# A change to a kernel

A Trainium2 kernel in raw Bass. Each change is traced through the code before it is run; then its result is given, and at the end why.

## The inputs

From the reference program:

~~~python
kernel_name = 'mk_adaln_attn_ffn_d1_seqx_r4_ac83b5'
~~~

The reference program's inputs, by name, type and shape:

~~~text
x: float32 [2, 1024, 256]
cond_8: float32 [2, 8]
L0_cond_W_base: float32 [256, 256]
L0_cond_b_base: float32 [256]
L0_cond_As: float32 [8, 16, 256]
L0_cond_Bs: float32 [8, 256, 16]
L0_attn_in_proj_w: float32 [1024, 256]
L0_attn_out_proj_w: float32 [256, 512]
L0_attn_conv_w_f: float32 [512, 4]
L0_attn_conv_b_f: float32 [512]
L0_attn_x_proj_w_f: float32 [48, 512]
L0_attn_dt_proj_w_f: float32 [512, 16]
L0_attn_dt_proj_b_f: float32 [512]
L0_attn_A_log_f: float32 [512, 16]
L0_attn_D_f: float32 [512]
L0_attn_conv_w_r: float32 [512, 4]
L0_attn_conv_b_r: float32 [512]
L0_attn_x_proj_w_r: float32 [48, 512]
L0_attn_dt_proj_w_r: float32 [512, 16]
L0_attn_dt_proj_b_r: float32 [512]
L0_attn_A_log_r: float32 [512, 16]
L0_attn_D_r: float32 [512]
L0_cond2_weight: float32 [8, 256, 256]
L0_cond2_mask: float32 [256, 256]
L0_cond2_bias: float32 [256]
L0_ffn_Wg: float32 [256, 8]
L0_ffn_bg: float32 [8]
L0_ffn_W1: float32 [8, 256, 1024]
L0_ffn_W2: float32 [8, 1024, 256]
L0_ffn_W3: float32 [8, 256, 1024]
~~~

## The kernel

This version passes the check below. Parts that the changes do not touch are left out, as marked.

~~~python
from contextlib import ExitStack
import numpy as np
import concourse.bass as bass
from concourse import mybir
F = mybir.dt.float32
I32 = mybir.dt.int32
U32 = mybir.dt.uint32
ALU = mybir.AluOpType
ACT = mybir.ActivationFunctionType
AX = mybir.AxisListType
NB, T, C = 2, 1024, 256
DI, NS, RK, KC = 512, 16, 16, 4
XD = RK + 2 * NS
E, H = 8, 1024
NTT = NB * T // 128
NT = (2 * NB * T + E * 127) // 128
PAD = KC - 1
NQ, NA = 2 * NB, 2 * NTT
FLIP, STRIDE = 6, 3
TPB = T // 128
# ... lines 21 to 24 left out
def at(q, s):
    return q * SL + s
# ... lines 27 to 41 left out
GATE_AT = {at(1, 44): (0, 1, 0), at(1, 45): (0, 1, 1), at(1, 49): (0, 1, 2), at(1, 50): (0, 1, 3),
           at(2, 3): (0, 0, 0), at(2, 4): (0, 0, 1), at(2, 8): (0, 0, 2), at(2, 9): (0, 0, 3),
           at(3, 30): (1, 1, 0), at(3, 31): (1, 1, 1), at(3, 35): (1, 1, 2), at(3, 36): (1, 1, 3)}
GATES = list(GATE_AT.values())
LATE_AT = {at(2, 57): 0, at(2, 61): 1, at(3, 6): 2, at(3, 10): 3}
YG_AT = {g + 3: x for g, x in GATE_AT.items() if g + 3 < NU}
XT_AT = {at(1, 56): (0, 1), at(2, 15): (0, 0), at(3, 42): (1, 1), at(3, 55): (1, 0)}
XT_NO = {(0, 1): 2, (0, 0): 3, (1, 1): 4, (1, 0): 5}
OUT_AT = {at(1, 55): (0, 1, 0), at(1, 56): (0, 1, 1), at(2, 14): (0, 0, 0), at(2, 15): (0, 0, 1),
          at(3, 41): (1, 1, 0), at(3, 42): (1, 1, 1)}
TILE_AT = {at(2, 49): (0, 4), at(2, 53): (0, 5), at(2, 62): (0, 6), at(3, 2): (0, 7),
           at(3, 11): (0, 0), at(3, 15): (0, 1), at(3, 19): (0, 2), at(3, 23): (0, 3),
# ... lines 54 to 59 stand in the diff
    return sum(flipped(k) for k in range(i + 1))
def plain(i):
    return i + 1 - flips(i)
def swapped(i):
    return i + 1 < NU and flipped(i + 1)
NF = (15 - FLIP) // STRIDE + 1
DU_AT = {16 * g + 1 + j: (g, j) for g in range(1, 16) for j in range(2)}
ROWS_AT = {max(at(q_, 32 * h_), 16 * (1 - q_ - h_)) + 3: (q_, h_) for q_ in range(NQ) for h_ in range(2)}
def kept_turned(q):
    return q % 2 == 0
# ... lines 70 to 76 stand in the diff
    ctx = ExitStack()
    with ctx:
        def sb(name, shape, dt=F):
            return ctx.enter_context(nc.sbuf_tensor(name, shape, dt))
        def sem(name):
            return ctx.enter_context(nc.semaphore("s_" + name))
        class Arena:
            def __init__(self, tensor):
                self.tensor, self.at = tensor, 0
# ... lines 86 to 98 left out
        PS = Y + [DU, U] + DE + P2
        X_dram = nc.dram_tensor("X_scratch", (NB * T, C), F, kind="Internal").ap()
        bc_dram = nc.dram_tensor("bc_scratch", (NB * 2, 2 * NS, T), F, kind="Internal").ap()
        arena = sb("arena", [128, 43 * T + 8 * PAD + T + 64])
        am = Arena(arena)
        X = [am.view(2, T) for _ in range(NB)]
        xp = am.view(4, T + 2 * PAD)
        xc = [am.view(4, T) for _ in range(2)]
        dt, ya = am.view(KD, TH), am.view(4, T)
        sc1, cdiag = am.view(2, TH), am.view(2, 4, 128)
        ring = am.view(NR, 2, 2, TH)
        hh, hc = am.view(NH, 2, TH), am.view(NP, 2, TH)
        duA, duT, uT = am.view(2, TH), am.view(4, 256), am.view(4, 256)
# ... lines 112 to 118 stand in the diff
        first = Arena(ring.rearrange("p a b n t -> p (a b n t)"))
        asm, bst, bss, wbT = first.view(C), first.view(C), first.view(NB, C), first.view(2, C)
        ident = sb("ident", [128, 128])
        wrep = sb("wrep", [128, NB])
        wmT = sb("wmT", [128, NB, 2, C])
        bb = sb("bb", [128, 2])
        ipT = sb("ipT", [128, 2, 2 * DI])
        opT = sb("opT", [128, 4, C])
        flip = sb("flip", [128, 128])[:, :]
        cw = flip[:, 0:8 * KC].rearrange("p (a m k) -> p a m k", a=2, m=4)
        cb = sb("cb", [128, 2, 4])
        xpT = sb("xpT", [128, 2, 4, XD])
        dtT = sb("dtT", [RK, 2, DI])
        dtb = sb("dtb", [128, 2, 4])
        An = sb("An", [128, 2, 4, NS])
        wg = sb("wg", [128, 2, E])
# ... lines 135 to 141 stand in the diff
        mi = sb("mi", [128, NTT, E], U32)
        warmed = sb("warmed", [128, 1])
        ones_r, bias2, bgr = rows[:, 0:128], rows[:, 128:128 + C], rows[:, 128 + C:128 + C + E]
# ... lines 145 to 150 stand in the diff
        w1, w3 = af.view(NW, 2, H), af.view(NW, 2, H)
        w2 = af.view(NW, 8, C)
        xi = af.view(3, C)
        xw = af.view(2, C)
        xsT = af.view(2, 2, 128)
        sg = af.view(2, 512)
        hT = af.view(2, 8, 128)
        yo = af.view(3, C)
        oh, pt = af.view(2, NTT, E), af.view(2, NTT, E)
        mm, cs, pa = (af.view(E, NTT) for _ in range(3))
        idxf, wt = af.view(NTT, 2), af.view(2, NTT)
# ... lines 162 to 164 left out
        posf, lof, hif = af.view(2, NTT), af.view(NA), af.view(NA)
        posi, loi, hii = (af.view(NA).bitcast(I32) for _ in range(3))
        tli = af.view(E).bitcast(I32)
        eid, tok, dest = (af.view(NT).bitcast(I32) for _ in range(3))
        hot, hit, rhs = af.view(NA, 128), af.view(NA, NT), af.view(NA, 2, NT)
        inv, tokf, desf = af.view(2, NT), af.view(NT), af.view(NT)
        lx = af.view(4, 2 * C)
        l_w0, l_x0, l_ip, l_w, l_w2c, l_x, l_rc = (sem("l_" + n) for n in ("w0", "x0", "ip", "w", "w2c", "x", "rc"))
        l_late = sem("l_late")
        l_dump, l_bc = sem("l_dump"), sem("l_bc")
        l_dt = sem("l_dt")
        l_cd, l_D = [sem(f"l_cd{k}") for k in range(2)], sem("l_D")
        l_ring = [sem(f"l_ring{k}") for k in range(NR)]
        l_st = [sem(f"l_st{k}") for k in range(2 + 4)]
        l_lx = [sem(f"l_lx{k}") for k in range(4)]
        l_w13 = [sem(f"l_w13_{k}") for k in range(NW)]
        l_w2 = [sem(f"l_w2_{k}") for k in range(NW)]
        l_xi = [sem(f"l_xi{k}") for k in range(3)]
        l_add = sem("l_add")
        W0, W1, WX, WL = 4 * 16, 8 * 16, 2 * 16, 4 * 16
        full = [sem(f"full{p}") for p in range(8)]
        freed = [sem(f"freed{p}") for p in range(8)]
        dv_bss, pe_wm, dv_wm, dv_An, ac_A, gp_dz, gp_pad, gp_dw = (
            sem(n) for n in ("bss", "pwm", "wm", "An", "A", "dz", "pad", "gdw"))
        ac_cv0, dv_cv, ac_xc, ac_sp, ac_se, ac_ln, gp_dt = (
            sem(n) for n in ("cv0", "cv", "xc", "sp", "se", "ln", "dt"))
        ac_dA, dv_du, gp_du, dv_u, gp_u, dv_sA, dv_sB, ac_hl, gp_hc, pe_y = (
            sem(n) for n in ("dA", "du", "gdu", "u", "gu_", "sA", "sB", "hl", "hc", "y"))
        dv_hc, dv_hl = sem("dhc"), sem("dhl")
        ac_dc = sem("dc")
        dv_dt, gp_u0 = sem("ddt"), sem("gu0")
        gp_ei, ac_rw = sem("gei"), sem("arw")
        pe_last = sem("ylast")
        pe_D, ac_ev = (sem(n) for n in ("D", "ev"))
        ac_yT, pe_back = sem("yT"), sem("back")
# ... lines 200 to 206 stand in the diff
        def whole(t):
            return t[tuple(slice(None) for _ in t.shape)]
        def unit(i):
            q, s = divmod(i, SL)
            return q, s // 32, s // 16 % 2, s % 16
        def width_at(q, th, m):
# ... lines 213 to 222 left out
        def cols_of(q, th):
            return slice(th * TH, th * TH + TH) if q % 2 == 0 else slice(T - th * TH - TH, T - th * TH)
        def nth_sum(q, th, m):
            return 8 * q + 4 * th + m + 1
        def odd_sum(q, th, m):
            return 8 * (q // 2) + 4 * th + m + 1
        def has_x(e, q, m, h):
            if q == 0 and h == 0:
                e.wait_ge(ac_xc, m + 1)
# ... lines 232 to 238 stand in the diff
            e.wait_ge(full[p], k)
            return p
        def is_read(e, name):
            p, k = place[name]
            e.wait_ge(freed[p], k)
        blk = ctx.enter_context(nc.Block())
        @blk.tensor
        def _(e):
            def take(name, banks):
                p = min(banks, key=lambda c: taken[c])
                taken[p] = len(place) + 1
                if turns[p]:
                    e.wait_ge(freed[p], turns[p])
                turns[p] += 1
                place[name] = (p, turns[p])
                return p
            def is_free(name):
                p, k = place[name]
                e.wait_ge(freed[p], k)
            early, both_side = [2, 3, 4, 5, 6, 7], [6, 7]
            def x1(b, h, m, banks):
# ... lines 260 to 265 left out
                t.then_inc(full[p], 1)
            def in_proj(b, m, h, banks):
# ... lines 268 to 273 left out
                t.then_inc(full[p], 1)
            def x_rows(q, h, banks, ks=(0, 1, 2, 3)):
# ... lines 276 to 282 left out
                if ks[-1] == 3:
                    t.then_inc(full[p], 1)
            def conv(q, m, h, ks, banks):
# ... lines 286 to 295 left out
                if ks[-1] == KC - 1:
                    t.then_inc(full[p], 1)
            def step_width(q, th, m, banks):
                is_free(("xd", q, th))
                p = take(("dt", q, th, m), banks)
                e.matmul(PS[p][:, :], dtT[:, q % 2, m * 128:m * 128 + 128], xd[0:RK, HB[th]], start=True,
                         stop=True).then_inc(full[p], 1)
            def second_weight(b, g):
# ... lines 304 to 311 left out
                if g == E - 1:
                    t.then_inc(full[p], 1)
            def gate(b, h, m, banks):
# ... lines 315 to 318 left out
                t.then_inc(full[p], 1)
            def out_block(b, h, mo, banks, ks=(0, 1, 2, 3)):
# ... lines 321 to 323 left out
                for k in ks:
                    if (b, h) == (1, 0):
                        e.wait_ge(dv_lg, k + 1)
# ... lines 327 to 330 left out
                if ks[-1] == 3:
                    t.then_inc(full[p], 1)
            def last_out(mo, k, whole_now):
                p = place["o", 1, 0, mo][0]
                e.wait_ge(dv_lg, 4 if whole_now else 3)
                t = e.matmul(PS[p][:, :], opT[:, k, mo * 128:mo * 128 + 128], ya[:, k, HB[0]], start=False,
                             stop=whole_now)
                if whole_now:
                    t.then_inc(full[p], 1)
            def tile(b, i, banks):
                cols = slice(i * 128, i * 128 + 128)
                for m in range(2):
                    is_free(("o", b, i // 4, m))
                if (b, i) == (0, 4):
                    is_free(("wb", NB - 1))
                p = take(("x2", b, i), banks)
                for k in range(2):
                    e.matmul(PS[p][:, 0:C], X[b][:, k, cols], wbot[:, b, k, :], start=(k == 0), stop=False)
                e.matmul(PS[p][:, 0:C], ones_r, bias2, start=False, stop=True)
# ... lines 350 to 368 stand in the diff
                    e.wait_ge(ac_yT, nth_sum(qe, the, 2 * pre + j))
                    for part in QUARTERS:
                        t = e.transpose(Y[j][:, part], ya[:, 2 * pre + j, cols_of(qe, the)][:, part], ident[:, :])
                    t.then_inc(pe_back, 1)
            def add_blocks(q, th, j, src, stop):
                if not turned(q, th):
                    return e.matmul(Y[j][:, :], ident[:, :], src, start=False, stop=stop)
                for part in QUARTERS:
                    t = e.matmul(Y[j][:, part], src[:, part], ident[:, :], start=False, stop=stop, is_transpose=True,
# ... lines 378 to 386 left out
            def first_sum(i, j):
                q, th, pr, n = unit(i)
                m = 2 * pr + j
                if i >= 16:
# ... lines 391 to 395 left out
                    else:
                        e.wait_ge(dv_lg, 2 * pre + j + 1)
# ... lines 398 to 406 left out
            def add(i):
# ... lines 408 to 418 left out
                if i == NU - 1:
                    e.matmul(Y[1][:, :], ident[:, :], hc[:, i % NP, 1, :], start=False, stop=True).then_inc(pe_last, 1)
                    e.wait_ge(dv_hc, owned(i))
                    e.matmul(Y[0][:, :], ident[:, :], hc[:, i % NP, 0, :], start=False, stop=True).then_inc(pe_y, 1)
# ... lines 423 to 438 left out
            e.wait_ge(dv_wm, NB)
# ... lines 440 to 456 left out
            e.wait_ge(l_late, WL)
            early_turns.extend(turns)
            taken[:] = [0] * 8
            for p in range(2):
                e.wait_ge(freed[p], turns[p])
            def side_work(i):
                side = both_side
# ... lines 464 to 477 left out
                if i in IN_AT:
                    in_proj(*IN_AT[i], side)
                if i in GATE_AT:
                    gate(*GATE_AT[i], side)
                if i in LATE_AT:
                    gate(1, 0, LATE_AT[i], side)
                if i in OUT_AT:
                    out_block(*OUT_AT[i], side, (0, 1))
                if i - 1 in OUT_AT:
                    out_block(*OUT_AT[i - 1], side, (2, 3))
# ... lines 488 to 496 stand in the diff
                cols = slice(i * 128, i * 128 + 128)
                p = take(("x2", 1, i), [2, 3, 6, 7])
                for k in range(2):
                    e.matmul(PS[p][:, 0:C], X[1][:, k, cols], wbot[:, 1, k, :], start=(k == 0), stop=False)
                e.matmul(PS[p][:, 0:C], ones_r, bias2, start=False, stop=True)
                for k in range(2):
                    t = e.transpose(PS[p][:, C + k * 128:C + k * 128 + 128], X[1][:, k, cols], ident[:, :])
                t.then_inc(full[p], 1)
# ... lines 505 to 531 left out
            for i in range(NU + LAG):
# ... lines 533 to 543 left out
                    out_block(1, 0, 1, both_side, (0, 1))
                if i >= LAG:
                    add(i - LAG)
            for mo in range(2):
                last_out(mo, 3, False)
            for mo in range(2):
                last_out(mo, 2, True)
# ... lines 551 to 580 stand in the diff
            e.wait_ge(l_rc, 16)
            e.matmul(PS[1][:, 0:128], ones, mf, start=True, stop=True).then_inc(pe_rx, 1)
# ... lines 583 to 591 stand in the diff
                    e.wait_ge(dv_rt, RT[f"hot{c // 8}"])
# ... lines 593 to 598 stand in the diff
                if i:
                    e.wait_ge(ac_xT, i)
                else:
                    e.wait_ge(dv_rt, RT["inv"])
                for k in range(2):
                    t = e.transpose(PS[4][:, k * 128:k * 128 + 128], xw[:, i % 2, k * 128:k * 128 + 128], ident[:, :])
# ... lines 605 to 638 left out
        def _(e):
# ... lines 640 to 644 left out
            def x1(b, h):
                for m in range(2):
# ... lines 647 to 649 left out
                    e.activation(X[b][:, m, HB[h]], PS[p][:, :], ACT.Identity, bias=bb[:, m:m + 1]).then_inc(freed[p], 1)
            def in_proj(b, m, h):
# ... lines 652 to 655 left out
                e.activation(xp[:, m, PAD + h * 512:PAD + h * 512 + 512], PS[p][:, :], ACT.Copy).then_inc(freed[p], 1)
            def first_conv(m):
                is_read(e, ("in", 0, m, 0))
                e.activation(xc[0][:, m, HB[0]], xp[:, m, 0:TH], ACT.Identity, bias=cb[:, 0, m:m + 1],
                             scale=cw[:, 0, m, 0:1]).then_inc(ac_cv0, 1)
            def first_silu(m):
                e.wait_ge(dv_cv, 3 * (m + 1))
                e.activation(xc[0][:, m, HB[0]], xc[0][:, m, HB[0]], ACT.Silu).then_inc(ac_xc, 1)
            def silu(q, m, h):
# ... lines 665 to 671 left out
                e.activation(xc[q % 2][:, m, HB[1 - h if q % 2 else h]], x, ACT.Silu,
                             bias=cb[:, q % 2, m:m + 1]).then_inc(freed[p], 1)
            def x_rows(q, h):
# ... lines 675 to 680 left out
                e.activation(xd[:, HB[h]], PS[p][0:XD, :], ACT.Copy).then_inc(freed[p], 1)
            def step_width(q, th, m):
# ... lines 683 to 688 left out
                bias = dtb[:, q % 2, m:m + 1]
                e.activation(dt[:, width_at(q, th, m), :], PS[p][:, :], ACT.Relu, bias=bias).then_inc(ac_sp, 1)
                if k >= 2:
                    width_is_whole(e, k - 2)
                e.activation(sc1[:, m % 2, :], PS[p][:, :], ACT.Abs, bias=bias).then_inc(freed[p], 1)
            def step_exp(q, th, pr):
                logs_too()
                for j in range(2):
                    is_read(e, ("dt", q, th, 2 * pr + j))
                    e.activation(sc1[:, j, :], sc1[:, j, :], ACT.Exp, scale=-1.0).then_inc(ac_se, 1)
            def first_ln():
                e.wait_ge(ac_se, 2)
                for j in (1, 0):
                    e.activation(sc1[:, j, :], sc1[:, j, :], ACT.Ln, bias=1.0).then_inc(ac_ln, 1)
            def step_ln(q, th, pr):
                logs_too()
                for j in range(2):
                    k = 8 * q + 4 * th + 2 * pr + j
                    e.wait_ge(ac_se, k + 1)
                    e.activation(sc1[:, j, :], sc1[:, j, :], ACT.Ln, bias=1.0).then_inc(ac_ln, 1)
            def gate(b, h, m):
                p = is_full(e, ("z", b, h, m))
                loaded[0] = "silu"
                if (b, h) == (1, 0):
                    e.activation(zl[m], PS[p][:, :], ACT.Silu).then_inc(freed[p], 1)
                else:
                    e.activation(PS[p][:, :], PS[p][:, :], ACT.Silu).then_inc(ac_z, 1)
            def keep_turned(i):
                if i in DU_AT:
                    g, j = DU_AT[i]
                    e.wait_ge(pe_dT, 2 * (g - 1) + j + 1)
                    e.activation(duT[:, :, j * 128:j * 128 + 128], DE[i % 2].rearrange("p (k d) -> p k d", k=4),
                                 ACT.Copy).then_inc(ac_kept, 1)
                else:
                    qr, h = ROWS_AT[i]
                    e.wait_ge(pe_bT, 2 * qr + h + 1)
                    e.activation(bT[:, qr % 2, h, :, :],
                                 DE[i % 2][:, 0:4 * XD].rearrange("p (k r) -> p k r", k=4)[:, :, RK + FLIP:RK + NS:STRIDE],
                                 ACT.Copy).then_inc(ac_kept, 1)
                e.wait_ge(ac_kept, sum(k in t for t in (DU_AT, ROWS_AT) for k in range(i + 1)))
            def decay(i):
# ... lines 730 to 752 left out
                if n == 0 and i:
                    e.wait_ge(gp_du, i // 16 + 1)
                    e.wait_ge(dv_u, plain(i - 1))
                    e.activation(DU[:, :], duA[:, 0, :], ACT.Copy).then_inc(ac_dc, 1)
# ... lines 757 to 764 left out
            def keep_last(i):
# ... lines 766 to 768 left out
                e.activation(hlast[:, 2 * pr + j:2 * pr + 2, n], hh[:, i % NH, j:2, TH - 1], ACT.Copy).then_inc(ac_hl, 1)
            def evac_turned(i):
                q, th, pr, n = unit(i)
                e.wait_ge(pe_y, i + 1)
                if q == 0 and th == 0:
                    is_full(e, ("wb", NB - 1))
                elif q == 2:
                    for mo in range(2):
                        is_full(e, ("o", 0, 0, mo))
                for j in range(2):
                    e.activation(ya[:, 2 * pr + j, cols_of(q, th)], Y[j][:, :], ACT.Copy).then_inc(ac_yT, 1)
            def evac(i):
                q, th, pr, n = unit(i)
                for j in range(2):
# ... lines 783 to 801 stand in the diff
            for m in range(2):
                is_full(e, ("x1", 0, m, 0))
            p = place["x1", 0, 0, 0][0]
            e.activation(X[0][:, 0, HB[0]], PS[p][:, :], ACT.Identity, bias=bb[:, 0:1]).then_inc(freed[p], 1)
            e.wait_ge(l_w, W1)
            e.wait_ge(l_dump, 16)
# ... lines 808 to 819 left out
            for i in range(NU):
# ... lines 821 to 846 left out
                if i - 2 in X1_AT and X1_AT[i - 2][2]:
                    x1(*X1_AT[i - 2][:2])
                if i - 2 in IN_AT:
                    in_proj(*IN_AT[i - 2])
                if i - 2 in GATE_AT and i - 1 not in GATE_AT:
                    for g in (i - 3, i - 2):
                        if g in GATE_AT:
                            gate(*GATE_AT[g])
                if i - 2 in LATE_AT:
# ... lines 856 to 876 stand in the diff
            def xT(i):
                e.wait_ge(pe_tx, i + 1)
                if i >= 2:
                    e.wait_ge(pe_gu, 4 * (i - 2) + 4)
                e.activation(xsT[:, i % 2, :, :].rearrange("p k t -> p (k t)"), PS[4][:, 0:C], ACT.Copy).then_inc(ac_xT, 1)
            def silu_gu(i, c):
# ... lines 883 to 886 left out
            def y_out(i):
# ... lines 888 to 890 left out
                e.activation(yo[:, i % 3, :], PS[7][:, 0:C], ACT.Copy).then_inc(ac_yo, 1)
# ... lines 892 to 901 left out
        def _(e):
            def first_conv(m, k):
# ... lines 904 to 908 left out
                e.scalar_tensor_tensor(acc, xp[:, m, k:k + TH], cw[:, 0, m, k:k + 1], acc, ALU.mult,
                                       ALU.add).then_inc(dv_cv, 1)
            def second_weights(b):
                p = is_full(e, ("wb", b))
                e.tensor_tensor(wbot[:, b, :, :].rearrange("p k o -> p (k o)"), X[1][:, 0, 0:512], PS[p][:, :],
                                ALU.mult).then_inc(freed[p], 1)
            def first_du():
                width_is_whole(e, 0)
                has_x(e, 0, 0, 0)
                e.tensor_tensor(DU[:, :], dt[:, 0, :], xc[0][:, 0, HB[0]], ALU.mult).then_inc(dv_du, 1)
            def u(i):
# ... lines 920 to 929 left out
                e.tensor_tensor(U[:, :], DU[:, :], ring[:, turn % NR, 0, i % 2, :], ALU.mult).then_inc(dv_u, 1)
            def second_scan(i):
# ... lines 932 to 943 left out
                e.tensor_tensor_scan(h[:, 1, :], decay, x, hlast[:, 2 * pr + 1, n:n + 1] if th else 0.0, ALU.mult,
                                     ALU.add).then_inc(dv_sA, 1)
            def first_scan(i):
# ... lines 947 to 955 left out
                e.tensor_tensor_scan(U[:, :] if own(i) else h[:, 0, :], h[:, 0, :], U[:, :],
                                     hlast[:, 2 * pr, n:n + 1] if th else 0.0, ALU.mult, ALU.add).then_inc(dv_sB, 1)
            def own_product(i):
# ... lines 959 to 966 left out
                e.tensor_tensor(hc[:, i % NP, 0, :], U[:, :], ring[:, turn % NR, 1, i % 2, :], ALU.mult).then_inc(dv_hc, 1)
            def gated(b, h, m):
# ... lines 969 to 971 left out
                e.tensor_tensor(ya[:, m, HB[h]], ya[:, m, HB[h]], PS[p][:, :], ALU.mult).then_inc(freed[p], 1)
            def last_gated(m):
                if m == 3:
                    e.wait_ge(pe_last, 1)
                else:
                    e.wait_ge(pe_y, at(3, 32 + 16 * (m // 2) + 16))
                is_read(e, ("z", 1, 0, m))
                e.tensor_tensor(ya[:, m, HB[0]], Y[m % 2][:, ::-1], zl[m], ALU.mult).then_inc(dv_lg, 1)
            def out_block(b, h, mo):
                p = is_full(e, ("o", b, h, mo))
# ... lines 982 to 988 stand in the diff
                    e.wait_ge(l_st[st], 32 * (TILE_NO[b, i] // 2))
# ... lines 990 to 996 stand in the diff
                e.max_index(mi[:, tt, :], mx[:, tt, :], PS[p][:, 0:E]).then_inc(freed[p], 1)
            def small_work(i):
                if i == 0:
                    second_weights(1)
                if i in YG_AT:
                    gated(*YG_AT[i])
                if i - 2 in OUT_AT:
                    out_block(*OUT_AT[i - 2])
                if i - 2 in TILE_AT:
                    tile(*TILE_AT[i - 2])
# ... lines 1007 to 1012 left out
            for b in range(NB):
                e.tensor_scalar(bss[:, b, :], bst[:, :], wrep[:, b:b + 1], 2.0, ALU.mult, ALU.mult).then_inc(dv_bss, 1)
            for b in range(NB):
                e.wait_ge(pe_wm, b + 1)
                e.tensor_tensor(wmT[:, b, :, :], PS[b][:, :].rearrange("p (k o) -> p k o", k=2), wbT[:, :, :],
                                ALU.add).then_inc(dv_wm, 1)
            e.wait_ge(l_x0, WX)
            p = is_full(e, ("x1", 0, 1, 0))
            e.tensor_scalar(X[0][:, 1, HB[0]], PS[p][:, :], bb[:, 1:2], None, ALU.add).then_inc(freed[p], 1)
# ... lines 1022 to 1025 left out
            e.tensor_scalar(An[:, :, :, :], An[:, :, :, :], -1.0, None, ALU.mult).then_inc(dv_An, 1)
            e.wait_ge(ac_sp, 1)
            e.wait_ge(ac_ln, 2)
            e.tensor_tensor(dt[:, 0, :], dt[:, 0, :], sc1[:, 0, :], ALU.add).then_inc(dv_dt, 1)
            for p in range(2, 4):
                if early_turns[p]:
                    e.wait_ge(freed[p], early_turns[p])
# ... lines 1033 to 1042 left out
                else:
                    second_scan(i)
                    first_scan(i)
                if own(i):
                    own_product(i)
                small_work(i)
            for m in (3, 2):
# ... lines 1050 to 1062 stand in the diff
            def after(name):
# ... lines 1064 to 1073 stand in the diff
            e.tensor_copy(idxf, mi[:, :, 0:2]).then_inc(dv_rt, 1)
            after("idx")
            e.wait_ge(l_rc, 16)
            e.tensor_tensor(oh, iot.rearrange("p (o a) e -> p o a e", o=1).to_broadcast([128, 2, NTT, E]),
                            idxf.rearrange("p a (s o) -> p s a o", o=1).to_broadcast([128, 2, NTT, E]),
                            ALU.is_equal).then_inc(dv_rt, 1)
            after("oh")
            e.tensor_tensor(mm.rearrange("p e a -> p a e"), oh[:, 0, :, :], oh[:, 1, :, :], ALU.add).then_inc(dv_rt, 1)
            e.wait_ge(ac_ex, 1)
            e.tensor_scalar(dn, ed, 1.0, None, ALU.add).then_inc(dv_rt, 1)
            after("dn")
            e.reciprocal(wt[:, 0, :], dn).then_inc(dv_rt, 1)
            after("rc")
            e.tensor_tensor(wt[:, 1, :], ed, wt[:, 0, :], ALU.mult).then_inc(dv_rt, 1)
            e.wait_ge(pe_rx, 1)
            flat = "p e a -> p (e a)"
            e.tensor_tensor_scan(cs.rearrange(flat), first_not.rearrange(flat), PS[1][:, 0:128], 0.0, ALU.mult,
                                 ALU.add).then_inc(dv_rt, 1)
            after("cs")
            e.tensor_scalar(tli[:, :], cs[:, :, NTT - 1], 127.0, None, ALU.add).then_inc(dv_rt, 1)
# ... lines 1094 to 1098 left out
            e.tensor_tensor(pa.rearrange(flat), pa.rearrange(flat), PS[0][:, 0:128], ALU.add).then_inc(dv_rt, 1)
# ... lines 1100 to 1102 left out
            e.tensor_tensor_scan(tend, ones[:, 0:E], tl, 0.0, ALU.mult, ALU.add).then_inc(dv_rt, 1)
# ... lines 1104 to 1109 left out
            e.scalar_tensor_tensor(pa, tst.rearrange("p (e o) -> p e o", o=1).to_broadcast([128, E, NTT]), 128.0, pa,
                                   ALU.mult, ALU.add).then_inc(dv_rt, 1)
            after("pa2")
            e.tensor_tensor(pt, oh, pa.rearrange("p e (o a) -> p o a e", o=1).to_broadcast([128, 2, NTT, E]),
                            ALU.mult).then_inc(dv_rt, 1)
            after("pt")
            e.tensor_reduce(posf, pt, AX.X, ALU.add).then_inc(dv_rt, 1)
            after("posf")
            e.tensor_copy(posi[:, :], posf.rearrange("p s a -> p (s a)")).then_inc(dv_rt, 1)
            after("posi")
            e.tensor_scalar(hii[:, :], posi[:, :], 7, None, ALU.arith_shift_right).then_inc(dv_rt, 1)
            e.tensor_scalar(loi[:, :], posi[:, :], 127, None, ALU.bitwise_and).then_inc(dv_rt, 1)
            after("hi")
# ... lines 1123 to 1136 stand in the diff
            after("inv")
            e.tensor_scalar(tokf, inv[:, 0, :], -1.0, None, ALU.add).then_inc(dv_rt, 1)
            e.scalar_tensor_tensor(desf, inv[:, 0, :], 0.0, dump[:, 0:1].to_broadcast([128, NT]), ALU.is_equal,
                                   ALU.mult).then_inc(dv_rt, 1)
            after("des0")
            e.tensor_tensor(desf, tokf, desf, ALU.add).then_inc(dv_rt, 1)
            after("des1")
            e.tensor_copy(dest[:, :], desf).then_inc(dv_rt, 1)
            def scale(i):
# ... lines 1146 to 1148 left out
                e.tensor_scalar(xw[:, i % 2, :], xi[:, i % 3, :], inv[:, 1, i:i + 1], None, ALU.mult).then_inc(dv_xw, 1)
            def hidden(i, c):
# ... lines 1151 to 1154 left out
                e.tensor_tensor(hT[:, i % 2, 4 * c:4 * c + 4, :].rearrange("p k t -> p (k t)"), PS[2 + c][:, :],
                                sg[:, c, :], ALU.mult).then_inc(dv_hm, 1)
# ... lines 1157 to 1163 left out
        def _(e):
            def first_du():
                width_is_whole(e, 1)
                has_x(e, 0, 1, 0)
                e.tensor_tensor(duA[:, 1, :], dt[:, 1, :], xc[0][:, 1, HB[0]], ALU.mult).then_inc(gp_du, 1)
            def du(g):
# ... lines 1170 to 1178 left out
                e.tensor_tensor(duA, dt[:, k:k + 2, :], xc[q % 2][:, 2 * pr:2 * pr + 2, HB[th]], ALU.mult).then_inc(gp_du, 1)
            def u(turn):
                e.wait_ge(gp_du, turn // 8 + 1)
                e.wait_ge(l_ring[turn % NR], 32 * (turn // NR + 1))
                if turn == 0:
                    for j, done in enumerate((gp_u0, gp_u)):
                        e.tensor_tensor(hh[:, j, 1, :], duA[:, 1, :], ring[:, 0, 0, j, :], ALU.mult).then_inc(done, 1)
# ... lines 1186 to 1194 left out
                if len(ws) == 1:
                    e.tensor_tensor(hh[:, at_[0], 1, :], duA[:, 1, :], ring[:, turn % NR, 0, ws[0], :],
                                    ALU.mult).then_inc(gp_u, 1)
                    return
                to = hh[:, at_[0]:at_[0] + 2, 1, :] if at_[0] < at_[1] else hh[:, at_[0]::-at_[0], 1, :]
                e.tensor_tensor(to, duA[:, 1:2, :].to_broadcast([128, 2, TH]), ring[:, turn % NR, 0, :, :],
                                ALU.mult).then_inc(gp_u, 1)
            def product(i):
# ... lines 1203 to 1209 left out
                if own(i):
                    e.tensor_tensor(hc[:, i % NP, 1, :], hh[:, i % NH, 1, :], ring[:, turn % NR, 1, i % 2, :],
                                    ALU.mult).then_inc(gp_hc, 1)
                    return
                c = ring[:, turn % NR, 1, i % 2, :].rearrange("p (o t) -> p o t", o=1).to_broadcast([128, 2, TH])
                e.tensor_tensor(hc[:, i % NP, :, :], hh[:, i % NH, :, :], c, ALU.mult).then_inc(gp_hc, 1)
# ... lines 1216 to 1219 left out
            e.tensor_tensor(dgw, ident[:, :].rearrange("p (o f) -> p o f", o=1).to_broadcast([128, NB * E, 128]),
                            condb[:, :, :].rearrange("p b (g o) -> p (b g) o", o=1).to_broadcast([128, NB * E, 128]),
                            ALU.mult).then_inc(gp_dw, 1)
            def step_widths(q, th, pr):
# ... lines 1224 to 1226 left out
                e.dma_start(dt[:, k % KD:k % KD + 2, :], sc1[:, :, :], accum_op=ALU.add).then_inc(l_dt, 16)
            e.wait_ge(ac_sp, 2)
            e.wait_ge(ac_ln, 1)
            e.tensor_tensor(dt[:, 1, :], dt[:, 1, :], sc1[:, 1, :], ALU.add).then_inc(gp_dt, 1)
# ... lines 1231 to 1240 left out
            e.wait_ge(dv_rt, RT["cmp"])
            for k, (to, by, w) in enumerate(((1, 5, 3), (1, 3, 2), (1, 2, 1))):
                if k:
                    e.wait_ge(gp_ei, k)
                e.tensor_tensor(cmpt[:, :, to:to + w], cmpt[:, :, to:to + w], cmpt[:, :, by:by + w],
                                ALU.add).then_inc(gp_ei, 1)
            e.wait_ge(gp_ei, 3)
            e.tensor_copy(eid[:, :], cmpt[:, :, 1]).then_inc(gp_ei, 1)
            e.wait_ge(dv_rt, RT["tok"])
# ... lines 1250 to 1258 left out
            def add_out(i):
                e.wait_ge(ac_yo, i + 1)
                e.wait_ge(l_add, 16 * i) if i else e.wait_ge(l_dump, 16)
                e.indirect_dma_start(out, bass.IndirectOffsetOnAxis(dest[:, i:i + 1], 0), yo[:, i % 3, :], None,
                                     compute_op=ALU.add).then_inc(l_add, 16)
            for i in range(3):
                fetch(i)
            for i in range(4):
                is_read(e, ("x2", 1, i))
                x2, xt = lx[:, i, 0:C], lx[:, i, C:2 * C]
                e.tensor_tensor(xt, xt, x2, ALU.add).then_inc(gp_sB, 1)
            for k in range(4):
                e.wait_ge(l_st[2 + k], 16)
            e.wait_ge(dv_rt, RT["des"])
# ... lines 1273 to 1279 left out
        def _(e):
# ... lines 1281 to 1289 left out
            e.dma_start(out[NB * T:, :], xp[:, 0, PAD:PAD + C]).then_inc(l_dump, 16)
            e.dma_start(ya.rearrange("p a (g f) -> p (a g) f", g=2), d["w2c"]).then_inc(l_w2c, 16)
            e.dma_start(X[1][:, 0, 0:512], d["maskT"]).then_inc(l_w2c, 16)
            for dst, k in ((wg, "wg"), (rows, "rows"), (opT, "opT"), (b2c, "b2c")):
                e.dma_start(whole(dst), d[k]).then_inc(l_late, 16)
# ... lines 1295 to 1302 left out
            def ring_load(turn):
# ... lines 1304 to 1307 left out
                    if owned(2 * (turn - NR) + 1):
                        e.wait_ge(dv_hc, owned(2 * (turn - NR) + 1))
                else:
                    e.wait_ge(dv_wm, NB)
                for w in range(2):
                    e.dma_start(ring[:, turn % NR, w, :, :],
# ... lines 1314 to 1320 stand in the diff
                is_read(e, ("x2", b, i))
                e.dma_start(out[tt * 128:tt * 128 + 128, :], sB).then_inc(l_st[st], 16)
            def conv_diag(q, m):
                if m >= 2:
                    is_full(e, ("cv", q, m - 2, 1))
                elif q:
                    is_full(e, ("cv", q - 1, m + 2, 1))
# ... lines 1328 to 1333 left out
            for i in range(NU + AHEAD):
# ... lines 1335 to 1348 left out
                if i == 4:
# ... lines 1350 to 1354 left out
                    e.dma_start(X[1], d["xT1"]).then_inc(l_x, 16)
                if i in XT_AT:
# ... lines 1357 to 1359 left out
                    e.dma_start(X[b][:, :, HB[h]], d[f"xT{b}"][:, :, HB[h]]).then_inc(l_x, 16)
                if i - AHEAD in TILE_AT:
                    store(*TILE_AT[i - AHEAD])
                if i == at(3, 32):
# ... lines 1364 to 1366 left out
                    e.dma_start(rv.tensor[:, 0:rv.at], d["rc"]).then_inc(l_rc, 16)
# ... lines 1368 to 1390 left out
            for i in range(4):
                e.wait_ge(gp_sB, i + 1)
# ... lines 1393 to 1399 left out
            e.wait_ge(l_add, 16 * NT)
def layout(i):
# ... lines 1402 to 1437 left out
    ids = np.tile(np.arange(NB * T, dtype=np.float32).reshape(NTT, 128).T + 1, (1, 2))
    o["rc"] = np.concatenate([
        np.broadcast_to(np.arange(E, dtype=np.float32), (128, NTT, E)).reshape(128, NTT * E),
        np.triu(np.ones((128, 128), np.float32), 1), np.ones((128, 128), np.float32),
        np.broadcast_to(lanes, (128, 128)), np.broadcast_to(np.arange(NT, dtype=np.float32), (128, NT)),
# ... lines 1443 to 1460 left out
~~~

## The check

Each version is built for the chip and then run in the instruction-level simulator with its race detector on. The run must end, and the outputs must be finite and agree with the reference within bounds. A version can fail by a data race, a semaphore race, a deadlock, NaN or inf, wrong values, a read of memory that it has not written, or a refusal by the build. The simulator fills memory that was never written with NaN and refuses most reads of bytes that still belong to an earlier tile.

## Change 1, to the kernel above

~~~diff
--- before.py
+++ after.py
@@ -54,6 +54,7 @@
            at(3, 46): (1, 4), at(3, 50): (1, 5), at(3, 54): (1, 6), at(3, 58): (1, 7)}
 TILES = list(TILE_AT.values()) + [(1, i) for i in range(4)]
 TILE_NO = {x: k for k, x in enumerate(TILES)}
+GW_AT = {at(1, 15): 0, at(1, 29): 1}
 def flipped(i):
     return i >= 16 and i % 16 >= FLIP and (i % 16 - FLIP) % STRIDE == 0
 def flips(i):
@@ -70,7 +71,8 @@
 def turned(q, th):
     return not (q == NQ - 1 and th)
 ROUTE = ["ed", "idx", "oh", "mm", "dn", "rc", "wt", "cs", "cf", "pa0", "sh", "pa1", "tl", "tend", "tst", "cmp", "pa2",
-         "pt", "posf", "posi", "hi", "lo", "hif", "lof", "hit", "rhs", "hot0", "hot1", "hot2", "hot3",
+         "pt", "posf", "posi", "hi", "lo", "hif", "lof", "hit0", "rhs0", "hot0", "hit1", "rhs1", "hot1",
+         "hit2", "rhs2", "hot2", "hit3", "rhs3", "hot3",
          "tok", "inv", "tokf", "des0", "des1", "des"]
 RT = {name: k + 1 for k, name in enumerate(ROUTE)}
 def build(nc, d, out):
@@ -112,7 +114,6 @@
         bT = am.view(2, 2, 4, NF)
         zl = [xp[:, m, 0:TH] for m in range(4)]
         held = cdiag.rearrange("p a (b k) f -> p a b (k f)", b=2)
-        sTt = [xc[0][:, c, 2 * C:4 * C] for c in range(2)]
         dgw = hc.rearrange("p a j t -> p (a j t)")[:, 0:NB * E * 128].rearrange("p (k f) -> p k f", f=128)
         xd = am.view(T)
         xd, rows = xd[0:XD, :], xd[64:65, 0:128 + C + E]
@@ -135,7 +136,6 @@
         b2c = sb("b2c", [128, 2])
         condb = flip[:, 8 * KC:8 * KC + NB * E].rearrange("p (b g) -> p b g", b=NB)
         wbot = sb("wbot", [128, NB, 2, C])
-        stg = sb("stg", [128, 2, C])
         hlast = sb("hlast", [128, 4, NS])
         diag = sb("diag", [128, 2, 128])
         mx = sb("mx", [128, NTT, E])
@@ -145,6 +145,10 @@
         rv = Arena(wmT[:, :, :, :].rearrange("p b k o -> p (b k o)"))
         iot, triu, ones, lane, tile_no, ids, dump, first_not = (
             rv.view(NTT, E), rv.view(128), rv.view(128), rv.view(128), rv.view(NT), rv.view(NA), rv.view(1), rv.view(E, NTT))
+        wflat = wmT[:, :, :, :].rearrange("p b k o -> p (b k o)")
+        botT = wflat[:, 0:4 * 128].rearrange("p (k c f) -> p k c f", k=2, c=2)
+        b2w = wflat[:, 5 * 128 + 128:7 * 128 + 128].rearrange("p (c f) -> p c f", c=2)
+        gwt = wflat[:, 8 * 128 - NB * 3 * E:8 * 128].rearrange("p (b f) -> p b f", b=NB)
         HB = [slice(0, 512), slice(512, 1024)]
         QUARTERS = [slice(k * 128, k * 128 + 128) for k in range(4)]
         af = Arena(arena)
@@ -200,7 +204,7 @@
         pe_dT, pe_bT, ac_uT, pe_u1, pe_u0, ac_kept = (sem(n) for n in ("dT", "bT", "uT", "pu1", "pu0", "kept"))
         l_flip = sem("l_flip")
         ac_z = sem("z")
-        ac_X, ac_XT, pe_lg, dv_mx, dv_lg, gp_sB = (sem(n) for n in ("X", "XT", "lg", "mx", "lgt", "gsB"))
+        ac_X, pe_lg, dv_mx, dv_lg, gp_sB = (sem(n) for n in ("X", "lg", "mx", "lgt", "gsB"))
         dv_rt, ac_ex, pe_rx, pe_inv = (sem(n) for n in ("rt", "ex", "rx", "inv"))
         dv_xw, pe_tx, ac_xT, pe_gu, ac_sg, dv_hm, pe_yy, ac_yo = (
             sem(n) for n in ("xw", "tx", "xT", "gu", "sg", "hm", "yy", "yo"))
@@ -232,7 +236,7 @@
             else:
                 is_read(e, ("cv", q, m, 1 - h if q % 2 else h))
         def tile_buffers(b, i):
-            return i % 2, held[:, i % 2, 0, :], held[:, i % 2, 1, :], stg[:, i % 2, :]
+            return i % 2, held[:, i % 2, 0, :], held[:, i % 2, 1, :]
         place, turns, taken, early_turns = {}, [0] * 8, [0] * 8, []
         def is_full(e, name):
             p, k = place[name]
@@ -350,19 +354,32 @@
                 for k in range(2):
                     t = e.transpose(PS[p][:, C + k * 128:C + k * 128 + 128], X[b][:, k, cols], ident[:, :])
                 t.then_inc(full[p], 1)
-            def tile_T(b, i, banks):
-                sX = tile_buffers(b, i)[1]
-                e.wait_ge(ac_X, TILE_NO[b, i] + 1)
-                p = take(("XT", b, i), banks)
+            def tile_lg(b, i, banks):
+                p = take(("lg", b, i), banks)
+                for k in range(NB):
+                    is_free(("gw", k))
+                cols = slice(i * 128, i * 128 + 128)
+                e.matmul(PS[p][:, 0:E], ident[:, :], gwt[:, 0, 2 * E:3 * E], start=True, stop=False)
                 for k in range(2):
-                    t = e.transpose(PS[p][:, k * 128:k * 128 + 128], sX[:, k * 128:k * 128 + 128], ident[:, :])
+                    t = e.matmul(PS[p][:, 0:E], X[b][:, k, cols], gwt[:, b, k * E:k * E + E], start=False, stop=(k == 1))
+                t.then_inc(pe_lg, 1)
+            def turn_wbot(b, banks):
+                is_free(("wb", b))
+                p = take(("bT", b), banks)
+                for k in range(2):
+                    for c in range(2):
+                        f = (2 * k + c) * 128
+                        t = e.transpose(PS[p][:, f:f + 128], wbot[:, b, k, c * 128:c * 128 + 128], ident[:, :])
                 t.then_inc(full[p], 1)
-            def tile_lg(b, i):
-                sT, p = tile_buffers(b, i)[3], place["XT", b, i][0]
-                e.wait_ge(ac_XT, TILE_NO[b, i] + 1)
+            def gate_weights(b, banks):
+                is_free(("bT", b))
+                p = take(("gw", b), banks)
                 for k in range(2):
-                    e.matmul(PS[p][:, 0:E], sT[:, k * 128:k * 128 + 128], wg[:, k, :], start=(k == 0), stop=False)
-                e.matmul(PS[p][:, 0:E], ones_r, bgr, start=False, stop=True).then_inc(pe_lg, 1)
+                    for c in range(2):
+                        e.matmul(PS[p][:, k * E:k * E + E], botT[:, k, c, :], wg[:, c, :], start=(c == 0), stop=(c == 1))
+                for c in range(2):
+                    e.matmul(PS[p][:, 2 * E:3 * E], b2w[:, c, :], wg[:, c, :], start=(c == 0), stop=False)
+                e.matmul(PS[p][:, 2 * E:3 * E], ones_r, bgr, start=False, stop=True).then_inc(full[p], 1)
             def turn_back(i):
                 qe, the, pre, _ = unit(i - 16)
                 for j in range(2):
@@ -488,9 +505,11 @@
                 if i in TILE_AT:
                     tile(*TILE_AT[i], side)
                 if i - 2 in TILE_AT:
-                    tile_T(*TILE_AT[i - 2], side)
-                if i - 4 in TILE_AT:
-                    tile_lg(*TILE_AT[i - 4])
+                    tile_lg(*TILE_AT[i - 2], side)
+                if i in GW_AT:
+                    turn_wbot(GW_AT[i], side)
+                if i - 6 in GW_AT:
+                    gate_weights(GW_AT[i - 6], side)
                 if i == NU - 2:
                     out_block(1, 0, 0, side, (0, 1))
             def last_x2(i):
@@ -551,30 +570,21 @@
             e.wait_ge(dv_sA, NU)
             e.wait_ge(dv_sB, NU)
             e.wait_ge(dv_hc, owned(NU - 1))
-            for h2 in range(2):
-                for c in range(2):
-                    take(("xT2", h2, c), [2 * h2 + 2 + c])
-            for h2 in range(2):
+            for i in range(4):
+                p = take(("lg", 1, i), [2 + i])
+                e.matmul(PS[p][:, 0:E], ident[:, :], gwt[:, 0, 2 * E:3 * E], start=True, stop=False)
+            for k in range(2):
+                is_free(("o", 1, 0, k))
+            for i in range(4):
+                p = place["lg", 1, i][0]
                 for k in range(2):
-                    is_free(("o", 1, 0, k))
-                    for c in range(2):
-                        p = place["xT2", h2, c][0]
-                        t = e.matmul(PS[p][:, 0:C], wbot[:, 1, k, c * 128:c * 128 + 128],
-                                     X[1][:, k, h2 * C:h2 * C + C], start=(k == 0), stop=(k == 1))
-                        if k == 1:
-                            t.then_inc(full[p], 1)
+                    t = e.matmul(PS[p][:, 0:E], X[1][:, k, i * 128:i * 128 + 128], gwt[:, 1, k * E:k * E + E],
+                                 start=False, stop=(k == 1))
+                t.then_inc(full[p], 1)
             def warm(n, p=7, w=2):
                 for _ in range(n):
                     e.matmul(PS[p][:, 0:w * C], ident[:, :], opT[:, 0:w, :].rearrange("p k o -> p (k o)"), start=True,
                              stop=True)
-            for p in (6, 7):
-                e.wait_ge(freed[p], turns[p])
-            for i in range(4):
-                p = take(("lg", i), [(0, 1, 6, 7)[i]])
-                for c in range(2):
-                    is_free(("xT2", i // 2, c))
-                    e.matmul(PS[p][:, 0:E], sTt[c][:, i * 128:i * 128 + 128], wg[:, c, :], start=(c == 0), stop=False)
-                e.matmul(PS[p][:, 0:E], ones_r, bgr, start=False, stop=True).then_inc(full[p], 1)
             last_x2(0)
             mf = mm.rearrange("p e a -> p (e a)")
             e.wait_ge(dv_rt, RT["mm"])
@@ -583,9 +593,7 @@
             e.matmul(PS[0][:, 0:128], triu, mf, start=True, stop=True).then_inc(pe_rx, 1)
             for i in range(1, 4):
                 last_x2(i)
-            for p in range(8):
-                e.wait_ge(freed[p], turns[p])
-            warm(2, 5)
+            is_free(("lg", 1, 2))
             for c in range(NA):
                 if c % 8 == 0:
                     e.wait_ge(ac_rw, c // 8 + 1)
@@ -593,6 +601,8 @@
                 t = e.matmul(PS[4][:, 0:2 * NT], hot[:, c, :], rhs[:, c, :, :].rearrange("p w i -> p (w i)"),
                              start=(c == 0), stop=(c == NA - 1))
             t.then_inc(pe_inv, 1)
+            for p in range(8):
+                e.wait_ge(freed[p], turns[p])
             warm(4, 5)
             def tx(i):
                 e.wait_ge(dv_xw, i + 1)
@@ -783,19 +793,29 @@
                     e.wait_ge(pe_back, odd_sum(q, th, 2 * pr + j))
                     e.activation(ya[:, 2 * pr + j, cols_of(q, th)], Y[j][:, ::-1], ACT.Copy).then_inc(ac_ev, 1)
             def tile(b, i):
-                st, sX, sB, sT = tile_buffers(b, i)
+                st, sX, sB = tile_buffers(b, i)
                 p = is_full(e, ("x2", b, i))
                 if TILE_NO[b, i] < 2:
                     is_full(e, ("cv", NQ - 1, 3, 1))
                 else:
                     e.wait_ge(l_st[st], 32 * (TILE_NO[b, i] // 2))
                 e.activation(sX, PS[p][:, 0:C], ACT.Copy).then_inc(ac_X, 1)
-            def tile_T(b, i):
-                st, sX, sB, sT = tile_buffers(b, i)
-                p = is_full(e, ("XT", b, i))
-                if st < 2 and TILE_NO[b, i] >= 2:
-                    e.wait_ge(pe_lg, TILE_NO[b, i] - 1)
-                e.activation(sT, PS[p][:, 0:C], ACT.Copy).then_inc(ac_XT, 1)
+            def gate_weights(i):
+                if i - 2 in GW_AT:
+                    b = GW_AT[i - 2]
+                    p = is_full(e, ("bT", b))
+                    if b:
+                        is_full(e, ("gw", b - 1))
+                    else:
+                        is_full(e, ("x1", 1, 1, 1))
+                        e.wait_ge(l_late, WL)
+                        for c in range(2):
+                            e.activation(b2w[:, c, :], ident[:, :], ACT.Identity, bias=b2c[:, c:c + 1], scale=0.0)
+                    e.activation(botT.rearrange("p k c f -> p (k c f)"), PS[p][:, :], ACT.Copy).then_inc(freed[p], 1)
+                if i - 8 in GW_AT:
+                    b = GW_AT[i - 8]
+                    p = is_full(e, ("gw", b))
+                    e.activation(gwt[:, b, :], PS[p][:, 0:3 * E], ACT.Copy).then_inc(freed[p], 1)
             e.wait_ge(gp_pad, 1)
             e.activation(warmed[:, :], xp[:, 0, 0:1], ACT.Silu)
             e.wait_ge(l_x0, WX)
@@ -856,21 +876,20 @@
                     gate(1, 0, LATE_AT[i - 2])
                 if i - 2 in TILE_AT:
                     tile(*TILE_AT[i - 2])
-                if i - 4 in TILE_AT:
-                    tile_T(*TILE_AT[i - 4])
-            e.wait_ge(l_late, WL)
-            for h2 in range(2):
-                p = is_full(e, ("xT2", h2, 0))
-                e.activation(sTt[0][:, h2 * C:h2 * C + C], PS[p][:, 0:C], ACT.Identity,
-                             bias=b2c[:, 0:1]).then_inc(freed[p], 1)
+                gate_weights(i)
             e.wait_ge(dv_rt, RT["ed"])
             e.activation(ed, ed, ACT.Exp).then_inc(ac_ex, 1)
-            for i in range(4):
+            wp = wt.rearrange("p s a -> p (s a)")
+            def last_tile(i):
                 p = is_full(e, ("x2", 1, i))
                 e.activation(lx[:, i, :], PS[p][:, :], ACT.Copy).then_inc(freed[p], 1)
-            e.wait_ge(dv_rt, RT["hit"])
-            wp = wt.rearrange("p s a -> p (s a)")
+            for i in range(3):
+                last_tile(i)
             for c in range(NA):
+                if c == 8:
+                    last_tile(3)
+                if c % 8 == 0:
+                    e.wait_ge(dv_rt, RT[f"hit{c // 8}"])
                 t = e.activation(rhs[:, c, 1, :], hit[:, c, :], ACT.Copy, scale=wp[:, c:c + 1])
                 if c % 8 == 7:
                     t.then_inc(ac_rw, 1)
@@ -982,7 +1001,7 @@
                 e.wait_ge(l_x, 16 * XT_NO[b, h])
                 e.tensor_tensor(X[b][:, mo, HB[h]], PS[p][:, :], X[b][:, mo, HB[h]], ALU.add).then_inc(freed[p], 1)
             def tile(b, i):
-                st, sX, sB, sT = tile_buffers(b, i)
+                st, sX, sB = tile_buffers(b, i)
                 p = place["x2", b, i][0]
                 e.wait_ge(ac_X, TILE_NO[b, i] + 1)
                 if st < 2 and TILE_NO[b, i] >= 2:
@@ -990,7 +1009,7 @@
                 e.tensor_tensor(sB, PS[p][:, C:2 * C], sX, ALU.add).then_inc(freed[p], 1)
             def tile_top(b, i):
                 tt = b * TPB + i
-                p = place["XT", b, i][0]
+                p = place["lg", b, i][0]
                 e.wait_ge(pe_lg, TILE_NO[b, i] + 1)
                 e.max(mx[:, tt, :], PS[p][:, 0:E]).then_inc(dv_mx, 1)
                 e.wait_ge(dv_mx, TILE_NO[b, i] + 1)
@@ -1050,13 +1069,8 @@
                 last_gated(m)
             for mo in range(2):
                 out_block(1, 0, mo)
-            e.wait_ge(l_late, WL)
-            for h2 in range(2):
-                p = is_full(e, ("xT2", h2, 1))
-                e.tensor_scalar(sTt[1][:, h2 * C:h2 * C + C], PS[p][:, 0:C], b2c[:, 1:2], None,
-                                ALU.add).then_inc(freed[p], 1)
             for i in range(4):
-                p = is_full(e, ("lg", i))
+                p = is_full(e, ("lg", 1, i))
                 e.max(mx[:, TPB + i, :], PS[p][:, 0:E]).then_inc(dv_mx, 1)
                 e.wait_ge(dv_mx, TILE_NO[1, i] + 1)
                 e.max_index(mi[:, TPB + i, :], mx[:, TPB + i, :], PS[p][:, 0:E]).then_inc(freed[p], 1)
@@ -1064,10 +1078,8 @@
                 e.wait_ge(dv_rt, RT[name])
             def column(v, n):
                 return v.rearrange("p (a o) -> p a o", o=1).to_broadcast([128, NA, n])
-            for i in range(4, TPB):
-                is_read(e, ("XT", 1, i))
-            for i in range(4):
-                is_read(e, ("lg", i))
+            for i in range(TPB):
+                is_read(e, ("lg", 1, i))
             for k in range(2):
                 e.wait_ge(l_st[k], 32 * 6)
             e.tensor_tensor(ed, mx[:, :, 1], mx[:, :, 0], ALU.subtract).then_inc(dv_rt, 1)
@@ -1123,14 +1135,15 @@
             e.tensor_copy(hif, hii[:, :]).then_inc(dv_rt, 1)
             after("lo")
             e.tensor_copy(lof, loi[:, :]).then_inc(dv_rt, 1)
-            after("hif")
-            e.tensor_tensor(hit, tile_no.rearrange("p (o e) -> p o e", o=1).to_broadcast([128, NA, NT]),
-                            column(hif, NT), ALU.is_equal).then_inc(dv_rt, 1)
-            after("hit")
-            e.tensor_tensor(rhs[:, :, 0, :], hit, column(ids, NT), ALU.mult).then_inc(dv_rt, 1)
-            for c in range(0, NA, 8):
-                e.tensor_tensor(hot[:, c:c + 8, :], lane.rearrange("p (o e) -> p o e", o=1).to_broadcast([128, 8, 128]),
-                                column(lof, 128)[:, c:c + 8, :], ALU.is_equal).then_inc(dv_rt, 1)
+            after("lof")
+            for g in range(4):
+                cs_ = slice(8 * g, 8 * g + 8)
+                e.tensor_tensor(hit[:, cs_, :], tile_no.rearrange("p (o e) -> p o e", o=1).to_broadcast([128, 8, NT]),
+                                column(hif, NT)[:, cs_, :], ALU.is_equal).then_inc(dv_rt, 1)
+                after(f"hit{g}")
+                e.tensor_tensor(rhs[:, cs_, 0, :], hit[:, cs_, :], column(ids, NT)[:, cs_, :], ALU.mult).then_inc(dv_rt, 1)
+                e.tensor_tensor(hot[:, cs_, :], lane.rearrange("p (o e) -> p o e", o=1).to_broadcast([128, 8, 128]),
+                                column(lof, 128)[:, cs_, :], ALU.is_equal).then_inc(dv_rt, 1)
             e.wait_ge(pe_inv, 1)
             e.tensor_scalar(tok[:, :], PS[4][:, 0:NT], -1.0, 0.0, ALU.add, ALU.max).then_inc(dv_rt, 1)
             e.tensor_copy(inv.rearrange("p w i -> p (w i)"), PS[4][:, 0:2 * NT]).then_inc(dv_rt, 1)
@@ -1314,7 +1327,7 @@
                                 bc_dram[q:q + 1, w * NS + 2 * n2:w * NS + 2 * n2 + 2, HB[th]].to_broadcast(
                                     [128, 2, TH])).then_inc(l_ring[turn % NR], 16)
             def store(b, i):
-                st, sX, sB, sT = tile_buffers(b, i)
+                st, sX, sB = tile_buffers(b, i)
                 tt = b * TPB + i
                 e.wait_ge(ac_X, TILE_NO[b, i] + 1)
                 e.dma_start(X_dram[tt * 128:tt * 128 + 128, :], sX).then_inc(l_st[st], 16)
~~~

### Trace

1. Hunks in order.
 - `GW_AT` adds units at(1,15) and at(1,29).
 - `ROUTE` splits hit/rhs/hot into four groups.
 - `sTt`, `stg` and `ac_XT` are removed.
 - `botT`, `b2w` and `gwt` become views of `wmT`.
 - PE: `tile_T` is replaced by a one-step `tile_lg`; `turn_wbot` and `gate_weights` are new (banks 6, 7); the tail logits use banks 2 to 5.
 - ACT: `tile_T` is dropped, `gate_weights(i)` is added, and the tail is reordered.
 - DVE: `tile_top` reads `place["lg", b, i]`; the routing is grouped by 8.
 - Sync: `store` unpacks three values.

2. Views. `wmT` has NB*2*C = 1024 columns. `botT` is 0 to 512, `b2w` is 768 to 1024, and `gwt` is 1024-48 = 976 to 1024. Does the overlap of `b2w` and `gwt` do harm? `gwt[:, 0]` (976 to 1000) is written after `is_full(e, ("gw", b))`, so the b=0 reads of `b2w` are finished. `gate_weights(1)` then reads a damaged `b2w[:, 1, :]`, but that only feeds `gwt[:, 1, 2 * E:3 * E]`, and every logit uses `gwt[:, 0, 2 * E:3 * E]`. The damaged result is finite and never used. `rv` takes 128+128+128+128+39+32+1+128 = 712 columns, which stays below 768.

3. Who writes `b2w` before PE reads it? ACT's two Identity activations carry no increment, and the `botT` copy after them increments `freed[p]`. PE waits on that through `is_free(("bT", b))`. The Trainium skill's TensorE page calls ACT strict FIFO, which speaks for the queue; the stronger fact that one instruction's increment covers the earlier ones is also relied on by the `t.then_inc(ac_rw, 1)` group of eight. `0*ident + b2c` gives 128 equal columns, so `b2w.T @ wg` is the same row in every partition, and adding `bgr` gives the bias. The algebra is right.

4. Overwriting `wmT` while x1 still needs it: ACT waits `is_full(e, ("x1", 1, 1, 1))` for b=0. `X1_AT` is left out, so whether that is the last x1 matmul cannot be read from the printed lines. For b=1 the `botT` overwrite waits for `("gw", 0)` to be full, which orders it after the PE reads.

5. The counts behind `take`. It runs `turns[p] += 1` and `place[name] = (p, turns[p])`. `is_full` runs `e.wait_ge(full[p], k)` with that same k. So each take on a bank must post `full[p]` exactly once and `freed[p]` exactly once. `turn_wbot` ends in `t.then_inc(full[p], 1)` and ACT frees it. `gate_weights` posts `full[p]` on its last matmul, and ACT's copy to `gwt` frees it. Both balance.

6. `tile_lg` under the same rule. Before, `tile_T` took the bank and posted `full[p]`, while `tile_lg` reused that bank through `place["XT", b, i][0]` and posted only `pe_lg`. Now `tile_lg` itself does `p = take(("lg", b, i), banks)`, and its only increment is `t.then_inc(pe_lg, 1)`. Is `full[p]` posted anywhere else for that take? Of its three matmuls, only the last carries an increment, and that is `pe_lg`. On DVE, `tile_top` waits `pe_lg` and its `max_index` posts `freed[p]`. So `freed` balances and `full[p]` falls one behind.

7. Run it. The first tile is at(2,49), so the first `tile_lg` is in unit at(2,51), on bank B of 6 and 7. Let `turns[B]` become t. `full[B]` remains t-1. DVE waits `pe_lg >= 1`, passes, and frees B, so `freed[B] = t`. The next take of B waits `freed[B] >= t`, passes, sets turns to t+1, and its producer posts `full[B]` = t. If that is a gate, an x2 or another ordinary side job, its consumer calls `is_full` and waits `full[B] >= t+1`. The only thing that can raise `full[B]` again is another take of B, which first waits `freed[B] >= t+1`, and that is posted only after the blocked consumer has read. PE and the consumer then wait on each other.

8. Could B be used only by `lg` takes and so escape? Consecutive `lg` takes on B need no `is_full`, but each deepens the lag by one. Twelve such takes run on banks 6 and 7 by `TILE_AT`. The same list `side` serves `LATE_AT` gates at at(2,57), at(2,61), at(3,6) and at(3,10), `OUT_AT` blocks at at(3,41), the x2 of every tile, and the final `out_block(1, 0, ...)`; `last_x2` also takes from `[2, 3, 6, 7]`. `take` picks the bank with the smallest `taken`, so it moves between the two. Some left-out side jobs decide the exact unit, but an `is_full` consumer on a lagging bank is reached on any choice: x2 of the later tiles is checked by `p = is_full(e, ("x2", b, i))` on ACT.

9. Does a surplus of `full` elsewhere make up the lag? The other printed producers (`step_width`, `tile`, `last_x2`, `last_out`, and the ends of x1, in_proj, x_rows, conv, second_weight, gate and out_block) post one each. The tail `lg` takes on banks 2 to 5 post `full[p]` properly, and those are other banks.

10. Remaining places. Tail `lg`: the waits `dv_sA >= NU`, `dv_sB >= NU` and `dv_hc >= owned(NU - 1)` stand before `take` on bank 2+i and cover the scans' use of these banks; `start=True` comes from the ident matmul and the later matmuls accumulate, one group per bank. `is_free(("o", 1, 0, k))` precedes the X[1] reads. `TILE_NO[1, i] + 1` runs 13 to 16, consistent with `dv_mx`. In the grouped routing, `hit0` is followed by `after(...)`, and ACT waits per group of 8 before reading `hit`. `rhs` slot 0 (DVE) and slot 1 (ACT) are disjoint; PE waits `hot{g}`, which comes after `rhs{g}` in ROUTE, as well as `ac_rw`. Bank 4 is cleared by `is_free(("lg", 1, 2))`. None of these is reached if step 7 holds.

11. Weighing. The missing `full[p]` post is certain on every schedule and arises in q=2, before the tail. The unseen `X1_AT` ordering is only possible trouble. The forecast is that consumers of bank 6 or 7 will wait for a `full` count that never comes, so the run will hang.

Verdict before the run: it deadlocks (chance of passing: 4 in 100).

### Result

The version deadlocked.

~~~text
DeadlockException: Deadlock detected!
simulate(): machine quiescent with 31 timeline(s) still parked — deadlock:
  core 0 I-12054: parked on SemWait { wait: SyncWait { sync_type: semaphore, id: 168, ant_name: Some("s_dA"), wait_mode: sem_ge_imm, wait_value: Some(191), wait_reg: None }, receive_overhead_ns: 11 }
  core 0 I-14805: parked on SemWait { wait: SyncWait { sync_type: semaphore, id: 173, ant_name: Some("s_sA"), wait_mode: sem_ge_imm, wait_value: Some(191), wait_reg: None }, receive_overhead_ns: 8 }
  core 0 I-16232: parked on SemWait { wait: SyncWait { sync_type: semaphore, id: 176, ant_name: Some("s_hc"), wait_mode: sem_ge_imm, wait_value: Some(192), wait_reg: None }, receive_overhead_ns: 0 }
  core 0 I-3319: parked on SemWait { wait: SyncWait { sync_type: semaphore, id: 151, ant_name: Some("s_freed6"), wait_mode: sem_ge_imm, wait_value: Some(51), wait_reg: None }, receive_overhead_ns: 29 }
[cut]
~~~

## Trying a fix

Steps 6 and 7 found it: `tile_lg` takes a bank without posting `full[p]`. The wait for 51 on `s_freed6` fits bank 6's unread take; `s_dA`, `s_sA` at 191 and `s_hc` at 192 are likely stalled behind. The message is cut. Each logit take must post `full[p]`, and `tile_top` must wait on it.

~~~diff
--- before.py
+++ after.py
@@ -363,5 +363,5 @@
                 for k in range(2):
                     t = e.matmul(PS[p][:, 0:E], X[b][:, k, cols], gwt[:, b, k * E:k * E + E], start=False, stop=(k == 1))
-                t.then_inc(pe_lg, 1)
+                t.then_inc(full[p], 1)
             def turn_wbot(b, banks):
                 is_free(("wb", b))
@@ -1010,6 +1010,5 @@
             def tile_top(b, i):
                 tt = b * TPB + i
-                p = place["lg", b, i][0]
-                e.wait_ge(pe_lg, TILE_NO[b, i] + 1)
+                p = is_full(e, ("lg", b, i))
                 e.max(mx[:, tt, :], PS[p][:, 0:E]).then_inc(dv_mx, 1)
                 e.wait_ge(dv_mx, TILE_NO[b, i] + 1)
~~~

Every `lg` take now posts `full[p]` once and is freed once, so later consumers on banks 6 and 7 reach their counts. `tile_top` still waits for the last logit matmul. A left-out wait on `pe_lg` would now hang, though its printed uses are gone. The reordered tail and grouped routing have not yet run to the end; their printed counts agree, so passing is more likely than not. Chance of passing: 80 in 100.

The patched version passed the check.

The run confirms that posting `full[p]` for each `lg` take lets the program end with agreeing outputs; the patched version was not run on a chip. The patch cures the fault by restoring the count; it replaces one wait by another on the same last matmul and gives up no part of the change. It leaves `pe_lg` declared but, in the printed lines, unused; that name could go if no left-out line uses it. The reordered tail and grouped routing passed together, not each alone.

## Why change 1 failed

The rule comes from `take` and `is_full`: `take` stores the bank's turn in `place`, and `is_full` waits for that count, so every take owes `full[p]` one post. Before the change `tile_T` made that post for the take, and `tile_lg` reused the bank without another, so a private `pe_lg` was harmless. A chip would hang too (not run): the Trainium skill's page on debugging hangs lists an unsatisfiable set of semaphore waits as a usual cause.

The trace in hindsight. The decisive steps are 5 to 7, and they hold: one post per take, the missing post, and the run to a consumer that waits for t+1. Recounted: the `rv` views give 712 columns, `b2w` spans 768 to 1024, `gwt` starts at 976, `TILE_AT` holds twelve tiles, and the tail waits run 13 to 16.

The result settles that the lag is not made up elsewhere. Step 4 rested on the left-out `X1_AT`. The patched version leaves that ordering as the change made it, so its pass shows that the check finds no fault there. Step 8 left the exact unit open, and the printed part of the message does not fix it either. The trace named no second fault, and the pass shows none.

To carry over. When a change alters which step takes a bank from a counted pool, check that each take still posts the full count as well as the freed count exactly once; a private semaphore in place of the full post leaves the later jobs on that bank one post short.
